# A change to a kernel

A Trainium2 kernel in Tile for eight cores. Each change is traced through the code before it is run; then its result is given, and at the end why.

## The inputs

From the reference program:

~~~python
kernel_name = 'mk_prb_d1_jaxref_r8_4c99b2'
~~~

The reference program's inputs, by name, type and shape, before any split over the cores:

~~~text
L0_attn_x: bfloat16 [8, 512, 128]
L0_attn_ln_w: bfloat16 [128]
L0_attn_ln_b: bfloat16 [128]
L0_attn_uv_w: bfloat16 [640, 128]
L0_attn_uv_b: bfloat16 [640]
L0_attn_gamma: bfloat16 [2, 128]
L0_attn_beta: bfloat16 [2, 128]
L0_attn_w: bfloat16 [127]
L0_attn_o_w: bfloat16 [128, 256]
L0_attn_o_b: bfloat16 [128]
L0_ffn_W_router: bfloat16 [128, 8]
L0_ffn_W_up: bfloat16 [8, 128, 512]
L0_ffn_W_down: bfloat16 [8, 512, 128]
L0_ffn_W_sh_up: bfloat16 [128, 512]
L0_ffn_W_sh_down: bfloat16 [512, 128]
~~~

## The kernel

This version passes the check below.

~~~python
import numpy as np
import ml_dtypes
import concourse.bass as bass
from concourse import mybir
BF = mybir.dt.bfloat16
F32 = mybir.dt.float32
ACT = mybir.ActivationFunctionType
ALU = mybir.AluOpType
ALL8 = ("core_a", "core_b", "hbm")
INV_FREQ = (
    "0000803fe5cf933fd5b0aa3f501cc53fa99ee33ff46c034096c4174044422f40c2624a4021b6694061f1864061d49b4000f3b340"
    "58cdcf4055f7ef40e68d0a4100002041dfc338410a5d5541646376412a438e413148a441bcb5bd41d612db4172fbfc41d5111242"
    "b9ad284279c94242c0ef604257e0814295fa95426031ad420000c842d6f4e642265a05431efe1943f4d331433e5a4d432b236d43"
    "c5eb8843271d9e434a96b64327d9d243d87bf343d8950c446d5822443b793b44b77d584400007a4406599044b0b0a644a67dc044"
    "f148de4467580045fb351445b7262b4571a44545dc3b6445b8c78345672d98454ebbaf4588eeca458957ea45934e0746"
)
def input_shard_spec():
    return {"L0_attn_x": (ALL8, None, None)}
def host_constants():
    inv = np.frombuffer(bytes.fromhex(INV_FREQ), dtype="<f4")
    pos = np.arange(512, dtype=np.float32)
    ang = (pos[:, None] * inv[None, :]).astype(np.float32).astype(np.float64)
    sin, cos = np.sin(ang).T, np.cos(ang).T
    c = np.concatenate([cos, cos], 0)
    s = np.concatenate([-sin, sin], 0)
    ident = np.eye(128)
    perm = np.roll(np.eye(128), 64, axis=1)
    return np.concatenate([ident, perm, c, s], 1).astype(ml_dtypes.bfloat16)
ENG = mybir.EngineType
def kernel(tc, ins, outs):
    nc = tc.nc
    x = ins["L0_attn_x"]
    out = outs[0]
    w_in = ins["L0_attn_w"]
    const = nc.inline_tensor(host_constants(), name="host_consts")
    rext = nc.dram_tensor("rext", [1024], BF)
    eps = 1e-5
    inv_s = float(1.0 / np.sqrt(128.0))
    with (
        tc.sbuf_pool(name="w", bufs=1) as wp,
        tc.sbuf_pool(name="a", bufs=1) as ap,
        tc.sbuf_pool(name="h", bufs=8) as hp,
        tc.psum_pool(name="pacc", bufs=1) as pacc,
    ):
        pools = {}
        def sb(shape, dt=BF, name=None, pool=ap):
            return pool.tile(shape, dt, name=name)
        def ps(shape, dt=F32, name=None):
            return pools["now"].tile(shape, dt, name=name, tag="w")
        with tc.manual_schedule(engines={ENG.PE, ENG.Activation, ENG.DVE, ENG.Pool, ENG.SP}):
            x_sb = sb([128, 4, 128], name="x_sb")
            nc.sync.dma_start(out=x_sb[:, 0:2, :].rearrange("p c d -> p (c d)"), in_=x[0, 0:256].rearrange("(p c) d -> p (c d)", c=2))
            nc.scalar.dma_start(out=x_sb[:, 2:4, :], in_=x[0, 256:512].rearrange("(c p) d -> p c d", c=2))
            wr = wp.tile([128, 8], BF, name="wr")
            nc.scalar.dma_start(out=wr[:], in_=ins["L0_ffn_W_router"][:, :])
            cols = wp.tile([128, 11], BF, name="cols")
            nc.scalar.dma_start(out=cols[:, 9:10], in_=ins["L0_attn_ln_w"][:].unsqueeze(1))
            nc.gpsimd.dma_start(out=cols[:, 10:11], in_=ins["L0_attn_ln_b"][:].unsqueeze(1))
            nc.scalar.preload_act_table(ACT.Silu)
            cst = wp.tile([128, 1280], BF, name="cst")
            nc.sync.dma_start(out=cst[:, 0:256], in_=const[:, 0:256])
            ident, perm = cst[:, 0:128], cst[:, 128:256]
            uvw = wp.tile([128, 5, 128], BF, name="uvw")
            nc.sync.dma_start(out=uvw[:], in_=ins["L0_attn_uv_w"][:, :].rearrange("(c p) h -> p c h", p=128))
            nc.sync.dma_start(out=cols[:, 0:5].unsqueeze(2), in_=bass.AP(ins["L0_attn_uv_b"], 0, [[1, 128], [128, 5], [1, 1]]), allow_slow_non_contiguous=True)
            nc.sync.dma_start(out=cols[:, 5:7].unsqueeze(2), in_=bass.AP(ins["L0_attn_gamma"], 0, [[1, 128], [128, 2], [1, 1]]), allow_slow_non_contiguous=True)
            nc.sync.dma_start(out=cols[:, 7:9].unsqueeze(2), in_=bass.AP(ins["L0_attn_beta"], 0, [[1, 128], [128, 2], [1, 1]]), allow_slow_non_contiguous=True)
            vb = wp.tile([1, 256], BF, name="vb")
            nc.sync.dma_start(out=vb[:], in_=ins["L0_attn_uv_b"][256:512].unsqueeze(0))
            nc.gpsimd.dma_start(out=rext[0:321].unsqueeze(1), in_=bass.AP(w_in, 0, [[0, 321], [1, 1]]))
            nc.sync.dma_start(out=bass.AP(rext, 321, [[127, 2], [1, 127]]), in_=bass.AP(w_in, 0, [[0, 2], [1, 127]]))
            nc.gpsimd.dma_start(out=rext[575:1024].unsqueeze(1), in_=bass.AP(w_in, 126, [[0, 449], [1, 1]]))
            ow = wp.tile([128, 256], BF, name="ow")
            nc.sync.dma_start(out=ow[:], in_=ins["L0_attn_o_w"][:, :])
            wup = wp.tile([128, 9, 512], BF, name="wup")
            wdn = wp.tile([128, 9, 4, 128], BF, name="wdn")
            nc.sync.dma_start(out=cst[:, 256:1280], in_=const[:, 256:1280])
            nc.sync.dma_start(out=wup[:, 8, :], in_=ins["L0_ffn_W_sh_up"][:, :])
            nc.sync.dma_start(out=wdn[:, 8], in_=ins["L0_ffn_W_sh_down"][:, :].rearrange("(p c) d -> p c d", c=4))
            toep = wp.tile([128, 896], BF, name="toep")
            nc.sync.dma_start(out=toep[:], in_=bass.AP(rext, 0, [[1, 128], [1, 896]]))
            ob = wp.tile([128, 128], BF, name="ob")
            nc.sync.dma_start(out=ob[:], in_=bass.AP(ins["L0_attn_o_b"], 0, [[0, 128], [1, 128]]))
            for g in range(2):
                es = slice(2 * g, 2 * g + 2)
                nc.sync.dma_start(out=wup[:, es, :], in_=ins["L0_ffn_W_up"][es, :, :].rearrange("e d h -> d e h"))
                nc.sync.dma_start(out=wdn[:, es], in_=ins["L0_ffn_W_down"][es, :, :].rearrange("e (p c) d -> p e c d", c=4))
            ones = wp.tile([128, 256], BF, name="ones")
            nc.vector.memset(ones[:], 1.0)
            nones = wp.tile([128, 128], BF, name="nones")
            nc.vector.memset(nones[:], -1.0 / 128.0)
            mhalf = wp.tile([128, 4], F32, name="mhalf")
            nc.vector.memset(mhalf[:], -0.5)
            phalf = wp.tile([128, 4, 2], F32, name="phalf")
            nc.vector.memset(phalf[:], 0.5)
            banks = [pacc.tile([128, 2, 256], F32, name=f"acc{h}") for h in range(2)]
            accs = [b[:].rearrange("p k n -> p (k n)")[:, 0:256].rearrange("p (k n) -> p k n", k=2) for b in banks]
            def warm(n):
                for _ in range(n):
                    nc.tensor.matmul(accs[1], lhsT=ones[:, 0:128], rhs=ones[:], start=True, stop=True)
            early = tc.psum_pool(name="pe", bufs=6)
            pools["now"] = early.__enter__()
            warm(11)
            pxT = ps([128, 4, 128], BF, "pxT")
            for k in range(4):
                nc.tensor.transpose(pxT[:, k, :], x_sb[:, k, :], ident)
            pcm = ps([128, 8], F32, "pcm")
            nc.tensor.matmul(pcm[:], lhsT=nones[:], rhs=wr[:], start=True, stop=True)
            warm(4)
            xT = sb([128, 4, 128], name="xT")
            nc.scalar.copy(xT[:], pxT[:])
            puvb = ps([128, 2, 128], BF, "puvb")
            puv = ps([128, 4, 128], BF, "puv")
            uvT = wp.tile([128, 6, 128], BF, name="uvT")
            st = sb([128, 4, 6], F32, "st")
            mv = sb([128, 4, 2], F32, "mv")
            rr = sb([128, 2, 4], F32, "rr")
            rst = sb([128, 2, 4], F32, "rst")
            vec = wp.tile([128, 2, 11], F32, name="vec")
            cm = sb([128, 2, 8], name="cm", pool=wp)
            def stats(k):
                nc.vector.bn_stats(out=st[:, k, :], in_=x_sb[:, k, :])
            def aggr(k):
                nc.vector.bn_aggr(out=mv[:, k, :], in_=st[:, k, :])
            def var2(h):
                hs = slice(2 * h, 2 * h + 2)
                nc.vector.tensor_scalar(out=rr[:, 1, hs], in0=mv[:, hs, 1], scalar1=1.0 + eps, scalar2=eps * eps, op0=ALU.mult, op1=ALU.add)
                nc.gpsimd.tensor_tensor(out=rst[:, 1, hs], in0=rr[:, 1, hs], in1=mhalf[:, hs], op=ALU.pow)
            stats(0)
            stats(1)
            aggr(0)
            aggr(1)
            var2(0)
            stats(2)
            stats(3)
            aggr(2)
            aggr(3)
            nc.vector.tensor_copy(cm[:, 0, :], pcm[:])
            var2(1)
            nc.vector.tensor_scalar(out=rr[:, 0, :], in0=mv[:, :, 1], scalar1=eps, scalar2=None, op0=ALU.add)
            nc.gpsimd.tensor_tensor(out=rst[:, 0, :], in0=rr[:, 0, :], in1=mhalf[:], op=ALU.pow)
            nc.vector.tensor_tensor(out=cm[:, 1, :], in0=pcm[:], in1=cm[:, 0, :], op=ALU.subtract)
            x2 = sb([128, 4, 128], name="x2")
            px2 = [ps([128, 2, 128], BF, f"px2{h}") for h in range(2)]
            x2T = sb([128, 512], name="x2T")
            pr = ps([128, 48], F32, "pr")
            def x2_part(k):
                nc.vector.tensor_scalar(out=x2[:, k, :], in0=x_sb[:, k, :], scalar1=mv[:, k, 0:1], scalar2=rst[:, 1, k : k + 1], op0=ALU.subtract, op1=ALU.mult)
                nc.tensor.transpose(px2[k // 2][:, k % 2, :], x2[:, k, :], ident)
            def x2T_half(h, eng):
                o = x2T[:, 0:256].rearrange("d (p c) -> d c p", c=2) if h == 0 else x2T[:, 256:512].rearrange("d (c p) -> d c p", c=2)
                i = px2[h][:]
                if eng is nc.scalar:
                    nc.scalar.activation(o, i, ACT.Identity, bias=vec[:, 0, 10:11], scale=vec[:, 0, 9:10])
                else:
                    nc.vector.tensor_scalar(out=o, in0=i, scalar1=vec[:, 0, 9:10], scalar2=vec[:, 0, 10:11], op0=ALU.mult, op1=ALU.add)
            nc.tensor.transpose(puvb[:, 0, :], uvw[:, 4, :], ident)
            nc.tensor.transpose(puvb[:, 1, :], uvw[:, 4, :], perm)
            nc.scalar.copy(uvT[:, 4:6, :], puvb[:])
            for k in range(4):
                for j, r in enumerate((wr[:], cm[:, 0, :], cm[:, 1, :])):
                    nc.tensor.matmul(pr[:, 8 * k : 8 * k + 8], lhsT=xT[:, k, :], rhs=r, start=j == 0, stop=j == 2)
            x2_part(0)
            x2_part(1)
            nc.vector.tensor_copy(vec[:, 0, 9:11], cols[:, 9:11])
            x2T_half(0, nc.scalar)
            for k in range(4):
                nc.tensor.transpose(puv[:, k, :], uvw[:, k, :], ident)
            nc.scalar.copy(uvT[:, 0:4, :], puv[:])
            x2_part(2)
            x2_part(3)
            top = sb([128, 4, 8], F32, "top")
            lg = sb([128, 4, 8], F32, "lg")
            tl = sb([128, 4, 2], F32, "tl")
            nmr = sb([128, 4], F32, "nmr")
            xn = sb([128, 4, 128], name="xn")
            nc.vector.tensor_copy(lg[:], pr[:, 0:32].rearrange("p (k e) -> p k e", k=4))
            nc.tensor.matmul(pr[:, 32:41], lhsT=perm, rhs=cols[:, 0:9], start=True, stop=True)
            warm(4)
            nc.vector.max(out=top[:, 0, :], in_=lg[:, 0, :])
            x2T_half(1, nc.vector)
            nc.vector.scalar_tensor_tensor(out=nmr[:], in0=mv[:, :, 0], scalar=-1.0, in1=rst[:, 0, :], op0=ALU.mult, op1=ALU.mult)
            for k in range(1, 4):
                nc.vector.max(out=top[:, k, :], in_=lg[:, k, :])
            nc.vector.tensor_copy(vec[:, 0, 0:9], cols[:, 0:9])
            nc.vector.tensor_tensor(out=tl[:], in0=top[:, :, 0:2], in1=rst[:, 0, :].unsqueeze(2).to_broadcast([128, 4, 2]), op=ALU.mult)
            def norm(k, eng):
                eng.tensor_scalar(out=xn[:, k, :], in0=x_sb[:, k, :], scalar1=rst[:, 0, k : k + 1], scalar2=nmr[:, k : k + 1], op0=ALU.mult, op1=ALU.add)
            norm(0, nc.gpsimd)
            norm(1, nc.gpsimd)
            nb = sb([128, 2, 512], name="nb")
            pba = [ps([128, 512], F32, "pba0")]
            pxn = ps([128, 4, 128], BF, "pxn")
            pba.append(ps([128, 512], F32, "pba1"))
            po = ps([128, 2, 128], BF, "po")
            for k in range(2):
                nc.tensor.matmul(pba[k][:], lhsT=uvT[:, 4 + k, :], rhs=x2T[:], start=True, stop=True)
            for k in range(2):
                nc.tensor.transpose(po[:, k, :], ow[:, bass.ts(k, 128)], ident)
            th = sb([128, 4, 2], F32, "th")
            nc.scalar.activation(th[:], tl[:], ACT.Tanh, scale=0.5)
            nc.vector.tensor_copy(vec[:, 1, 0:9], pr[:, 32:41])
            for k in range(2):
                nc.scalar.activation(nb[:, k, :], pba[k][:], ACT.Silu, bias=vec[:, k, 4:5])
            gb = sb([128, 2, 4], F32, "gb", wp)
            pb = sb([128, 4, 2], F32, "pb")
            psm = sb([128, 4], F32, "psm")
            pi = sb([128, 4], F32, "pi")
            cw = sb([128, 4, 2], F32, "cw")
            sq = sb([128, 4, 2], F32, "sq")
            m0 = sb([128, 4, 8], F32, "m0")
            m1 = sb([128, 4, 8], F32, "m1")
            sc = sb([128, 4, 8], name="sc")
            ra = [sb([128, 2, 512], name=f"rope{j}") for j in range(2)]
            qk = sb([128, 2, 512], name="qk")
            rope_t = cst[:, 256:1280].rearrange("p (k n) -> p k n", k=2)
            def rope_ts(j, k):
                nc.vector.tensor_scalar(out=ra[j][:, k, :], in0=nb[:, k, :], scalar1=gb[:, k, j : j + 1], scalar2=gb[:, k, 2 + j : 3 + j], op0=ALU.mult, op1=ALU.add)
            def rope_mul(j, eng):
                eng.tensor_tensor(out=ra[j][:], in0=ra[j][:], in1=rope_t, op=ALU.mult)
            def rope_add(j):
                nc.vector.tensor_tensor(out=qk[:, j, :], in0=ra[j][:, 0, :], in1=ra[j][:, 1, :], op=ALU.add)
            def masks(t):
                nc.vector.tensor_tensor(out=(m0, m1)[t][:], in0=lg[:], in1=top[:, :, t : t + 1].to_broadcast([128, 4, 8]), op=ALU.is_equal)
            def scales(h):
                ks = slice(2 * h, 2 * h + 2)
                for t, m in enumerate((m0, m1)):
                    nc.vector.tensor_tensor(out=m[:, ks, :], in0=m[:, ks, :], in1=sq[:, ks, t : t + 1].to_broadcast([128, 2, 8]), op=ALU.mult)
                nc.vector.tensor_tensor(out=sc[:, ks, :], in0=m0[:, ks, :], in1=m1[:, ks, :], op=ALU.add)
            norm(2, nc.vector)
            nc.vector.tensor_scalar(out=pb[:], in0=th[:], scalar1=0.5, scalar2=0.5, op0=ALU.mult, op1=ALU.add)
            norm(3, nc.vector)
            nc.vector.scalar_tensor_tensor(out=psm[:], in0=pb[:, :, 0], scalar=1e-6, in1=pb[:, :, 1], op0=ALU.add, op1=ALU.add)
            nc.vector.tensor_copy(gb[:], vec[:, :, 5:9])
            nc.vector.reciprocal(pi[:], psm[:])
            nc.vector.tensor_scalar(out=gb[:, :, 0:4:2], in0=vec[:, :, 5:9:2], scalar1=inv_s, scalar2=None, op0=ALU.mult)
            nc.vector.tensor_tensor(out=cw[:], in0=pb[:], in1=pi[:].unsqueeze(2).to_broadcast([128, 4, 2]), op=ALU.mult)
            for h in range(2):
                ks = slice(2 * h, 2 * h + 2)
                nc.gpsimd.tensor_tensor(out=sq[:, ks, :], in0=cw[:, ks, :], in1=phalf[:, ks, :], op=ALU.pow)
            for k in range(4):
                nc.tensor.transpose(pxn[:, k, :], xn[:, k, :], ident)
            xnT = sb([128, 512], name="xnT")
            nc.scalar.copy(xnT[:], pxn[:].rearrange("d k p -> d (k p)"))
            owT = wp.tile([128, 2, 128], BF, name="owT")
            nc.vector.tensor_copy(owT[:], po[:])
            rope_ts(0, 0)
            rope_ts(1, 0)
            masks(0)
            masks(1)
            scales(0)
            rope_ts(1, 1)
            rope_ts(0, 1)
            early.__exit__(None, None, None)
            late = tc.psum_pool(name="pl", bufs=3, reuse_waits="tile")
            pools["now"] = late.__enter__()
            v = sb([128, 4, 256], name="v")
            for g in range(2):
                nc.tensor.matmul(banks[g][:], lhsT=ones[0:1, 0:128], rhs=vb[:].unsqueeze(1).to_broadcast([1, 2, 256]), start=True, stop=False)
                for k in range(2):
                    nc.tensor.matmul(banks[g][:, k, :], lhsT=x2T[:, bass.ts(2 * g + k, 128)], rhs=uvT[:, 2:4, :], start=False, stop=k == 1)
                nc.scalar.activation(v[:, 2 * g : 2 * g + 2, :], banks[g][:], ACT.Silu)
            resid = sb([128, 4, 128], F32, "resid")
            uT = sb([128, 2, 512], name="uT")
            def project_u():
                p = ps([128, 2, 512], F32, "pu")
                for k in range(2):
                    nc.tensor.matmul(p[:, k, :], lhsT=uvT[:, k, :], rhs=x2T[:], start=True, stop=True)
                return p
            def act_u(p):
                for k in range(2):
                    nc.scalar.activation(uT[:, k, :], p[:, k, :], ACT.Silu, bias=vec[:, 0, k : k + 1])
            def down(acc, hh, e, cols=(0, 1), start=False, last=False):
                for cs in ((0, 1), (2, 3)):
                    for j, t in enumerate(cols):
                        for c in cs:
                            nc.tensor.matmul(acc[:, j, :], lhsT=hh[:, c, 128 * t : 128 * t + 128], rhs=wdn[:, e, c, :], start=start and j + c == 0, stop=last and j == len(cols) - 1 and c == 3)
            scT = sb([8, 512], name="scT")
            scb = sb([128, 8, 512], name="scb")
            xe = sb([128, 8, 512], name="xe")
            def scales_T(h, step):
                if step == 0:
                    for k in range(2):
                        nc.tensor.matmul(banks[0][0:8, h, bass.ts(k, 128)], lhsT=sc[:, 2 * h + k, :], rhs=ident, start=True, stop=True)
                else:
                    nc.scalar.copy(scT[:, 256 * h : 256 * h + 256], banks[0][0:8, h, :])
            def spread(h):
                for e in range(2):
                    nc.tensor.matmul(banks[1 - h][:, e, :], lhsT=ident[0:8, e : e + 1].to_broadcast([8, 128]), rhs=scT[:, 256 * h : 256 * h + 256], start=True, stop=True)
            def X01(h):
                cs = slice(256 * h, 256 * h + 256)
                for e in range(2):
                    nc.vector.tensor_tensor(out=xe[:, e, cs], in0=xnT[:, cs], in1=banks[1 - h][:, e, :], op=ALU.mult)
            kT = sb([128, 4, 512], name="kT")
            g_ = sb([128, 2, 512], name="g_")
            mines = [sb([128, 2, 128], name="mine0")] + [sb([128, 1, 128], name=f"mine{h}") for h in (1, 2)]
            residb = sb([128, 1, 128], F32, "residb")
            units = [(0, 0, 256), (1, 0, 256), (0, 256, 256), (1, 256, 256)] + [(e, 0, 256) for e in range(2, 8)]
            units += [(e, 256, 256) for e in range(2, 6)] + [(e, t, 128) for t in (256, 384) for e in (6, 7)]
            units += [(8, 0, 256), (8, 256, 256)]
            hhs = {}
            pas = []
            def U(i, later=False, act=True, dummies=0, parts=(slice(0, 4),)):
                e, t0, n = units[i]
                p = ps([128, 4, n], F32, "pup")
                r = hp.tile([128, 4, n], BF, name="r", tag="r")
                hh = hp.tile([128, 4, n], BF, name="hh", tag="hh")
                for _ in range(dummies):
                    nc.tensor.matmul(p[:, 0, :], lhsT=ones[:, 0:128], rhs=ones[:, 0:n], start=True, stop=True)
                for c in range(4):
                    nc.tensor.matmul(p[:, c, :], lhsT=wup[:, e, c:512:4], rhs=xe[:, e, t0 : t0 + n] if e < 8 else xnT[:, t0 : t0 + n], start=True, stop=True)
                hhs[i] = hh
                def square(eng=nc.vector, part=None):
                    for cs in parts if part is None else parts[part : part + 1]:
                        if eng is None:
                            nc.scalar.activation(r[:, cs, :], p[:, cs, :], ACT.Relu)
                        else:
                            eng.tensor_tensor(out=hh[:, cs, :], in0=r[:, cs, :], in1=r[:, cs, :], op=ALU.mult)
                if act:
                    square(None)
                if not later:
                    square()
                return square
            def D(i, acc=None, cols=None, **kw):
                e, t0, n = units[i]
                down(accs[t0 // 256] if acc is None else acc, hhs[i], e, range(n // 128) if cols is None else cols, **kw)
            pqs = []
            def PS(g):
                p = ps([128, 2, 512], F32, "pq")
                for k in range(2):
                    nc.tensor.matmul(p[:, k, :], lhsT=qk[:, 1, bass.ts(2 * g + k, 128)], rhs=qk[:, 0, :], start=True, stop=True)
                b = hp.tile([128, 2, 512], BF, name="bk", tag="r")
                for k in range(2):
                    c = 2 * g + k
                    nc.vector.tensor_tensor(out=b[:, k, :], in0=p[:, k, :], in1=toep[:, 128 * c : 128 * c + 512][:, ::-1], op=ALU.add)
                pqs.append(b)
            rks = {}
            def PK(g, eng, step):
                if step == 0:
                    rks[g] = hp.tile([128, 2, 512], BF, name="rk", tag="r")
                    nc.scalar.activation(rks[g][:], pqs[g][:], ACT.Relu)
                else:
                    eng.tensor_tensor(out=kT[:, 2 * g : 2 * g + 2, :], in0=rks[g][:], in1=rks[g][:], op=ALU.mult)
            def A(c, es=(0, 1)):
                if c == 0:
                    pas.append(ps([128, 2, 512], F32, "pa"))
                for e in es:
                    nc.tensor.matmul(pas[0][:, e, :], lhsT=v[:, c, bass.ts(e, 128)], rhs=kT[:, c, :], start=c == 0, stop=c == 3)
            as_ = sb([128, 2, 512], name="as_")
            def G(step):
                if step == 0:
                    nc.scalar.copy(as_[:], pas[0][:])
                else:
                    nc.vector.tensor_tensor(out=g_[:], in0=as_[:], in1=uT[:], op=ALU.mult)
            def O(h, acc, cols=(0, 1)):
                for j, t in enumerate(cols):
                    for e in range(2):
                        g = g_[:, e, t:256:2] if h == 0 else g_[:, e, 256 + 128 * t : 384 + 128 * t]
                        nc.tensor.matmul(acc[:, j, :], lhsT=g, rhs=owT[:, e, :], start=False, stop=False)
            def X(e):
                nc.gpsimd.tensor_tensor(out=xe[:, e, :], in0=xnT[:], in1=scb[:, e, :], op=ALU.mult)
            def add(o, a, b):
                nc.vector.tensor_tensor(out=o, in0=a, in1=b, op=ALU.add)
            rope_mul(1, nc.gpsimd)
            scales(1)
            sq18 = U(18, later=True, act=False)
            scales_T(0, 0)
            scales_T(0, 1)
            sq18(None)
            sq19 = U(19, later=True, act=False)
            spread(0)
            scales_T(1, 0)
            scales_T(1, 1)
            for e in range(2, 8):
                nc.sync.dma_start(out=scb[:, e, :], in_=scT[e : e + 1, :].unsqueeze(1).to_broadcast([1, 128, 512]))
            for g in range(2, 4):
                es = slice(2 * g, 2 * g + 2)
                nc.sync.dma_start(out=wup[:, es, :], in_=ins["L0_ffn_W_up"][es, :, :].rearrange("e d h -> d e h"))
                nc.sync.dma_start(out=wdn[:, es], in_=ins["L0_ffn_W_down"][es, :, :].rearrange("e (p c) d -> p e c d", c=4))
            sq19(None)
            X01(0)
            rope_mul(0, nc.vector)
            sq0 = U(0, later=True, dummies=4)
            spread(1)
            rope_add(0)
            rope_add(1)
            X01(1)
            sq18(nc.gpsimd)
            sq19(nc.gpsimd)
            for e in range(2, 8):
                X(e)
            for a, b in ((x_sb[:], xn[:]), (resid[:], ob[:].unsqueeze(1).to_broadcast([128, 4, 128]))):
                nc.gpsimd.tensor_tensor(out=resid[:], in0=a, in1=b, op=ALU.add)
            sq1 = U(1, later=True)
            PS(0)
            sq0()
            sq1()
            U(2)
            PK(0, nc.vector, 0)
            PK(0, nc.vector, 1)
            D(18, start=True)
            PS(1)
            U(3)
            act_u(project_u())
            PK(1, nc.vector, 0)
            PK(1, nc.vector, 1)
            D(0)
            D(1)
            D(19, start=True)
            A(0)
            A(1)
            D(2)
            U(4)
            D(3)
            U(5)
            A(2)
            A(3)
            G(0)
            G(1)
            D(4)
            U(6)
            D(5)
            U(7)
            for i in range(8, 13):
                square = U(i, later=True)
                if i == 8:
                    O(0, accs[0])
                    O(1, accs[1], (0,))
                D(i - 2, last=i - 2 == 9)
                if i == 11:
                    add(mines[0][:], accs[0], resid[:, 0:2, :])
                square()
            U(13)
            D(11)
            U(14)
            U(15)
            D(12)
            U(16)
            D(13, accs[1], (0,))
            square = U(17, later=True, parts=(slice(0, 2), slice(2, 4)))
            D(14, accs[1])
            D(15, accs[1], last=True)
            add(mines[1][:], accs[1][:, 0:1, :], resid[:, 2:3, :])
            square(part=0)
            square(part=1)
            add(residb[:], accs[1][:, 1:2, :], resid[:, 3:4, :])
            D(13, accs[0], (1,), start=True)
            O(1, accs[0], (1,))
            D(16, accs[0])
            D(17, accs[0], last=True)
            add(mines[2][:], accs[0][:, 0:1, :], residb[:])
            late.__exit__(None, None, None)
        spans = (
            (0, 256, mines[0][:], nc.sync),
            (256, 384, mines[1][:], nc.sync),
            (384, 448, mines[2][0:64], nc.scalar),
            (448, 512, mines[2][64:128], nc.sync),
        )
        got = [ap.tile([128, (b - a) // 16 * 128], BF, name=f"got{a}") for a, b, _, _ in spans]
        with tc.collective(replica_groups=[list(range(8))], shared_outs=[g[:] for g in got], sems=len(spans)) as cc:
            for j, (_, _, src, _) in enumerate(spans):
                cc.remote_dma_broadcast_einops(got[j][:], src.rearrange("p c d -> p (c d)"), remote_sem=cc.sems[j], repeat="R (q c) f -> S (R q) (c f)", sizes={"q": 16})
            for j in range(len(spans)):
                cc.wait_inc(cc.sems[j], 16, acquire=[got[j][:]])
        for j, (a, b, _, queue) in enumerate(spans):
            queue.dma_start(out=out[:, a:b, :].rearrange("r (q c) d -> r q (c d)", q=16), in_=got[j][:])
~~~

## The check

Each version is built for the chip and then run in the instruction-level simulator with its race detector on. The run must end, and the outputs must be finite and agree with the reference within bounds. A version can fail by a data race, a semaphore race, a deadlock, NaN or inf, wrong values, a read of memory that it has not written, or a refusal by the build. The simulator fills memory that was never written with NaN and refuses most reads of bytes that still belong to an earlier tile. Tile gives a tile its slot at its first write; tiles of one tag take their slots in the order in which the code first writes them, while other ready work may be reordered; a deadlock over slots is found when the kernel is built.

## Change 1, to the kernel above

~~~diff
--- before.py
+++ after.py
@@ -1,3 +1,4 @@
+import re
 import numpy as np
 import ml_dtypes
 import concourse.bass as bass
@@ -77,14 +78,20 @@
             nc.sync.dma_start(out=cst[:, 256:1280], in_=const[:, 256:1280])
             nc.sync.dma_start(out=wup[:, 8, :], in_=ins["L0_ffn_W_sh_up"][:, :])
             nc.sync.dma_start(out=wdn[:, 8], in_=ins["L0_ffn_W_sh_down"][:, :].rearrange("(p c) d -> p c d", c=4))
+            def load_up(g):
+                es = slice(2 * g, 2 * g + 2)
+                nc.sync.dma_start(out=wup[:, es, :], in_=ins["L0_ffn_W_up"][es, :, :].rearrange("e d h -> d e h"))
+            def load_down(g):
+                es = slice(2 * g, 2 * g + 2)
+                nc.sync.dma_start(out=wdn[:, es], in_=ins["L0_ffn_W_down"][es, :, :].rearrange("e (p c) d -> p e c d", c=4))
+            load_up(0)
             toep = wp.tile([128, 896], BF, name="toep")
             nc.sync.dma_start(out=toep[:], in_=bass.AP(rext, 0, [[1, 128], [1, 896]]))
             ob = wp.tile([128, 128], BF, name="ob")
             nc.sync.dma_start(out=ob[:], in_=bass.AP(ins["L0_attn_o_b"], 0, [[0, 128], [1, 128]]))
-            for g in range(2):
-                es = slice(2 * g, 2 * g + 2)
-                nc.sync.dma_start(out=wup[:, es, :], in_=ins["L0_ffn_W_up"][es, :, :].rearrange("e d h -> d e h"))
-                nc.sync.dma_start(out=wdn[:, es], in_=ins["L0_ffn_W_down"][es, :, :].rearrange("e (p c) d -> p e c d", c=4))
+            load_down(0)
+            load_up(1)
+            load_down(1)
             ones = wp.tile([128, 256], BF, name="ones")
             nc.vector.memset(ones[:], 1.0)
             nones = wp.tile([128, 128], BF, name="nones")
@@ -176,7 +183,8 @@
             xn = sb([128, 4, 128], name="xn")
             nc.vector.tensor_copy(lg[:], pr[:, 0:32].rearrange("p (k e) -> p k e", k=4))
             nc.tensor.matmul(pr[:, 32:41], lhsT=perm, rhs=cols[:, 0:9], start=True, stop=True)
-            warm(4)
+            for g in range(2):
+                nc.tensor.matmul(banks[g][:], lhsT=ones[0:1, 0:128], rhs=vb[:].unsqueeze(1).to_broadcast([1, 2, 256]), start=True, stop=False)
             nc.vector.max(out=top[:, 0, :], in_=lg[:, 0, :])
             x2T_half(1, nc.vector)
             nc.vector.scalar_tensor_tensor(out=nmr[:], in0=mv[:, :, 0], scalar=-1.0, in1=rst[:, 0, :], op0=ALU.mult, op1=ALU.mult)
@@ -252,203 +260,156 @@
             rope_ts(1, 1)
             rope_ts(0, 1)
             early.__exit__(None, None, None)
-            late = tc.psum_pool(name="pl", bufs=3, reuse_waits="tile")
+            late = tc.psum_pool(name="pl", bufs=1, reuse_waits="tile")
             pools["now"] = late.__enter__()
             v = sb([128, 4, 256], name="v")
             for g in range(2):
-                nc.tensor.matmul(banks[g][:], lhsT=ones[0:1, 0:128], rhs=vb[:].unsqueeze(1).to_broadcast([1, 2, 256]), start=True, stop=False)
                 for k in range(2):
                     nc.tensor.matmul(banks[g][:, k, :], lhsT=x2T[:, bass.ts(2 * g + k, 128)], rhs=uvT[:, 2:4, :], start=False, stop=k == 1)
-                nc.scalar.activation(v[:, 2 * g : 2 * g + 2, :], banks[g][:], ACT.Silu)
             resid = sb([128, 4, 128], F32, "resid")
             uT = sb([128, 2, 512], name="uT")
-            def project_u():
-                p = ps([128, 2, 512], F32, "pu")
-                for k in range(2):
-                    nc.tensor.matmul(p[:, k, :], lhsT=uvT[:, k, :], rhs=x2T[:], start=True, stop=True)
-                return p
-            def act_u(p):
-                for k in range(2):
-                    nc.scalar.activation(uT[:, k, :], p[:, k, :], ACT.Silu, bias=vec[:, 0, k : k + 1])
-            def down(acc, hh, e, cols=(0, 1), start=False, last=False):
-                for cs in ((0, 1), (2, 3)):
-                    for j, t in enumerate(cols):
-                        for c in cs:
-                            nc.tensor.matmul(acc[:, j, :], lhsT=hh[:, c, 128 * t : 128 * t + 128], rhs=wdn[:, e, c, :], start=start and j + c == 0, stop=last and j == len(cols) - 1 and c == 3)
             scT = sb([8, 512], name="scT")
             scb = sb([128, 8, 512], name="scb")
             xe = sb([128, 8, 512], name="xe")
-            def scales_T(h, step):
-                if step == 0:
-                    for k in range(2):
-                        nc.tensor.matmul(banks[0][0:8, h, bass.ts(k, 128)], lhsT=sc[:, 2 * h + k, :], rhs=ident, start=True, stop=True)
-                else:
-                    nc.scalar.copy(scT[:, 256 * h : 256 * h + 256], banks[0][0:8, h, :])
-            def spread(h):
-                for e in range(2):
-                    nc.tensor.matmul(banks[1 - h][:, e, :], lhsT=ident[0:8, e : e + 1].to_broadcast([8, 128]), rhs=scT[:, 256 * h : 256 * h + 256], start=True, stop=True)
-            def X01(h):
-                cs = slice(256 * h, 256 * h + 256)
-                for e in range(2):
-                    nc.vector.tensor_tensor(out=xe[:, e, cs], in0=xnT[:, cs], in1=banks[1 - h][:, e, :], op=ALU.mult)
             kT = sb([128, 4, 512], name="kT")
+            as_ = sb([128, 2, 512], name="as_")
             g_ = sb([128, 2, 512], name="g_")
             mines = [sb([128, 2, 128], name="mine0")] + [sb([128, 1, 128], name=f"mine{h}") for h in (1, 2)]
             residb = sb([128, 1, 128], F32, "residb")
             units = [(0, 0, 256), (1, 0, 256), (0, 256, 256), (1, 256, 256)] + [(e, 0, 256) for e in range(2, 8)]
             units += [(e, 256, 256) for e in range(2, 6)] + [(e, t, 128) for t in (256, 384) for e in (6, 7)]
             units += [(8, 0, 256), (8, 256, 256)]
-            hhs = {}
-            pas = []
-            def U(i, later=False, act=True, dummies=0, parts=(slice(0, 4),)):
-                e, t0, n = units[i]
-                p = ps([128, 4, n], F32, "pup")
-                r = hp.tile([128, 4, n], BF, name="r", tag="r")
-                hh = hp.tile([128, 4, n], BF, name="hh", tag="hh")
-                for _ in range(dummies):
-                    nc.tensor.matmul(p[:, 0, :], lhsT=ones[:, 0:128], rhs=ones[:, 0:n], start=True, stop=True)
-                for c in range(4):
-                    nc.tensor.matmul(p[:, c, :], lhsT=wup[:, e, c:512:4], rhs=xe[:, e, t0 : t0 + n] if e < 8 else xnT[:, t0 : t0 + n], start=True, stop=True)
-                hhs[i] = hh
-                def square(eng=nc.vector, part=None):
-                    for cs in parts if part is None else parts[part : part + 1]:
-                        if eng is None:
-                            nc.scalar.activation(r[:, cs, :], p[:, cs, :], ACT.Relu)
-                        else:
-                            eng.tensor_tensor(out=hh[:, cs, :], in0=r[:, cs, :], in1=r[:, cs, :], op=ALU.mult)
-                if act:
-                    square(None)
-                if not later:
-                    square()
-                return square
-            def D(i, acc=None, cols=None, **kw):
-                e, t0, n = units[i]
-                down(accs[t0 // 256] if acc is None else acc, hhs[i], e, range(n // 128) if cols is None else cols, **kw)
-            pqs = []
-            def PS(g):
-                p = ps([128, 2, 512], F32, "pq")
-                for k in range(2):
-                    nc.tensor.matmul(p[:, k, :], lhsT=qk[:, 1, bass.ts(2 * g + k, 128)], rhs=qk[:, 0, :], start=True, stop=True)
-                b = hp.tile([128, 2, 512], BF, name="bk", tag="r")
-                for k in range(2):
-                    c = 2 * g + k
-                    nc.vector.tensor_tensor(out=b[:, k, :], in0=p[:, k, :], in1=toep[:, 128 * c : 128 * c + 512][:, ::-1], op=ALU.add)
-                pqs.append(b)
-            rks = {}
-            def PK(g, eng, step):
-                if step == 0:
-                    rks[g] = hp.tile([128, 2, 512], BF, name="rk", tag="r")
-                    nc.scalar.activation(rks[g][:], pqs[g][:], ACT.Relu)
-                else:
-                    eng.tensor_tensor(out=kT[:, 2 * g : 2 * g + 2, :], in0=rks[g][:], in1=rks[g][:], op=ALU.mult)
-            def A(c, es=(0, 1)):
-                if c == 0:
-                    pas.append(ps([128, 2, 512], F32, "pa"))
-                for e in es:
-                    nc.tensor.matmul(pas[0][:, e, :], lhsT=v[:, c, bass.ts(e, 128)], rhs=kT[:, c, :], start=c == 0, stop=c == 3)
-            as_ = sb([128, 2, 512], name="as_")
-            def G(step):
-                if step == 0:
-                    nc.scalar.copy(as_[:], pas[0][:])
-                else:
-                    nc.vector.tensor_tensor(out=g_[:], in0=as_[:], in1=uT[:], op=ALU.mult)
-            def O(h, acc, cols=(0, 1)):
+            p, r, hh = {}, {}, {}
+            mul, relu = ALU.mult, ACT.Relu
+            def psum(name, shape, slot):
+                p[name] = pools["now"].tile(shape, F32, name=f"p{name}", tag=f"w{slot}")
+                return p[name]
+            def down(acc, i, cols=None, start=False, last=False):
+                cols = range(units[i][2] // 128) if cols is None else cols
+                for cs in ((0, 1), (2, 3)):
+                    for j, t in enumerate(cols):
+                        for c in cs:
+                            nc.tensor.matmul(acc[:, j, :], lhsT=hh[i][:, c, 128 * t : 128 * t + 128], rhs=wdn[:, units[i][0], c, :], start=start and j + c == 0, stop=last and j == len(cols) - 1 and c == 3)
+            def out_proj(acc, h, cols, last=False):
                 for j, t in enumerate(cols):
                     for e in range(2):
                         g = g_[:, e, t:256:2] if h == 0 else g_[:, e, 256 + 128 * t : 384 + 128 * t]
-                        nc.tensor.matmul(acc[:, j, :], lhsT=g, rhs=owT[:, e, :], start=False, stop=False)
-            def X(e):
-                nc.gpsimd.tensor_tensor(out=xe[:, e, :], in0=xnT[:], in1=scb[:, e, :], op=ALU.mult)
-            def add(o, a, b):
-                nc.vector.tensor_tensor(out=o, in0=a, in1=b, op=ALU.add)
-            rope_mul(1, nc.gpsimd)
+                        nc.tensor.matmul(acc[:, j, :], lhsT=g, rhs=owT[:, e, :], start=False, stop=last and j == len(cols) - 1 and e == 1)
+            def op_T(i, eng, slot, last):
+                for k in range(2):
+                    nc.tensor.matmul(banks[0][0:8, i, bass.ts(k, 128)], lhsT=sc[:, 2 * i + k, :], rhs=ident, start=True, stop=True)
+            copied = []
+            def op_C(i, eng, slot, last):
+                o, src = scT[:, 256 * i : 256 * i + 256], banks[0][0:8, i, :]
+                if eng is nc.scalar:
+                    nc.scalar.copy(o, src)
+                else:
+                    nc.vector.tensor_copy(o, src)
+                copied.append(i)
+                if len(copied) == 2:
+                    for e in range(8):
+                        nc.sync.dma_start(out=scb[:, e, :], in_=scT[e : e + 1, :].unsqueeze(1).to_broadcast([1, 128, 512]))
+                    for g in (2, 3):
+                        load_up(g)
+                        load_down(g)
+            def op_V(i, eng, slot, last):
+                nc.scalar.activation(v[:, 2 * i : 2 * i + 2, :], banks[i][:], ACT.Silu)
+            def op_X(e, eng, slot, last):
+                eng.tensor_tensor(out=xe[:, e, :], in0=xnT[:], in1=scb[:, e, :], op=mul)
+            def op_U(i, eng, slot, last):
+                e, t0, n = units[i]
+                src = xe[:, e, t0 : t0 + n] if 2 <= e < 8 else xnT[:, t0 : t0 + n]
+                psum(i, [128, 4, n], slot)
+                for c in range(4):
+                    nc.tensor.matmul(p[i][:, c, :], lhsT=wup[:, e, c:512:4], rhs=src, start=True, stop=True)
+            def op_r(i, eng, slot, last):
+                e, _, n = units[i]
+                r[i] = sb([128, 4, n], name=f"r{i}")
+                if eng is nc.vector:
+                    eng.tensor_scalar(out=r[i][:], in0=p[i][:], scalar1=0.0, scalar2=None, op0=ALU.max)
+                    return
+                for cs in (slice(0, 2), slice(2, 4)) if i == 17 else (slice(0, 4),):
+                    nc.scalar.activation(r[i][:, cs, :], p[i][:, cs, :], relu)
+            def op_t(i, eng, slot, last):
+                e, t0, n = units[i]
+                eng.tensor_tensor(out=r[i][:], in0=r[i][:], in1=scb[:, e, t0 : t0 + n].unsqueeze(1).to_broadcast([128, 4, n]), op=mul)
+            def op_h(i, eng, slot, last):
+                hh[i] = sb([128, 4, units[i][2]], name=f"hh{i}")
+                for cs in (slice(0, 2), slice(2, 4)) if i == 17 else (slice(0, 4),):
+                    eng.tensor_tensor(out=hh[i][:, cs, :], in0=r[i][:, cs, :], in1=r[i][:, cs, :], op=mul)
+            def op_D(i, eng, slot, last):
+                if i == 13 and slot == "a":
+                    down(accs[1], 13, (0,))
+                elif i == 13:
+                    down(accs[0], 13, (1,), start=True)
+                elif i in (16, 17):
+                    down(accs[0], i, last=last)
+                else:
+                    down(accs[units[i][1] // 256], i, start=i in (18, 19), last=last)
+            def op_rope(j, eng, slot, last):
+                eng.tensor_tensor(out=ra[j][:], in0=ra[j][:], in1=rope_t, op=mul)
+            def op_qk(j, eng, slot, last):
+                nc.vector.tensor_tensor(out=qk[:, j, :], in0=ra[j][:, 0, :], in1=ra[j][:, 1, :], op=ALU.add)
+            def op_PU(_, eng, slot, last):
+                psum("u", [128, 2, 512], slot)
+                for k in range(2):
+                    nc.tensor.matmul(p["u"][:, k, :], lhsT=uvT[:, k, :], rhs=x2T[:], start=True, stop=True)
+            def op_au(_, eng, slot, last):
+                for k in range(2):
+                    nc.scalar.activation(uT[:, k, :], p["u"][:, k, :], ACT.Silu, bias=vec[:, 0, k : k + 1])
+            bk = [sb([128, 2, 512], name=f"bk{g}") for g in range(2)]
+            rk = [sb([128, 2, 512], name=f"rk{g}") for g in range(2)]
+            def op_PS(g, eng, slot, last):
+                psum(f"s{g}", [128, 2, 512], slot)
+                for k in range(2):
+                    nc.tensor.matmul(p[f"s{g}"][:, k, :], lhsT=qk[:, 1, bass.ts(2 * g + k, 128)], rhs=qk[:, 0, :], start=True, stop=True)
+            def op_bk(g, eng, slot, last):
+                for k in range(2):
+                    c = 2 * g + k
+                    nc.vector.tensor_tensor(out=bk[g][:, k, :], in0=p[f"s{g}"][:, k, :], in1=toep[:, 128 * c : 128 * c + 512][:, ::-1], op=ALU.add)
+            def op_rk(g, eng, slot, last):
+                nc.scalar.activation(rk[g][:], bk[g][:], relu)
+            def op_kT(g, eng, slot, last):
+                eng.tensor_tensor(out=kT[:, 2 * g : 2 * g + 2, :], in0=rk[g][:], in1=rk[g][:], op=mul)
+            def op_A(c, eng, slot, last):
+                if c == 0:
+                    psum("a", [128, 2, 512], slot)
+                for e in range(2):
+                    nc.tensor.matmul(p["a"][:, e, :], lhsT=v[:, c, bass.ts(e, 128)], rhs=kT[:, c, :], start=c == 0, stop=c == 3)
+            def op_G(i, eng, slot, last):
+                if i == 0:
+                    nc.scalar.copy(as_[:], p["a"][:])
+                else:
+                    nc.vector.tensor_tensor(out=g_[:], in0=as_[:], in1=uT[:], op=mul)
+            def op_O(i, eng, slot, last):
+                if i == 0:
+                    out_proj(accs[0], 0, (0, 1), last)
+                elif slot == "a":
+                    out_proj(accs[1], 1, (0,))
+                else:
+                    out_proj(accs[0], 1, (1,), last)
+            def op_res(i, eng, slot, last):
+                a, b = ((x_sb[:], xn[:]), (resid[:], ob[:].unsqueeze(1).to_broadcast([128, 4, 128])))[i]
+                nc.gpsimd.tensor_tensor(out=resid[:], in0=a, in1=b, op=ALU.add)
+            def op_mine(i, eng, slot, last):
+                a, b = ((accs[0], resid[:, 0:2, :]), (accs[1][:, 0:1, :], resid[:, 2:3, :]), (accs[0][:, 0:1, :], residb[:]))[i]
+                nc.vector.tensor_tensor(out=mines[i][:], in0=a, in1=b, op=ALU.add)
+            def op_residb(_, eng, slot, last):
+                nc.vector.tensor_tensor(out=residb[:], in0=accs[1][:, 1:2, :], in1=resid[:, 3:4, :], op=ALU.add)
             scales(1)
-            sq18 = U(18, later=True, act=False)
-            scales_T(0, 0)
-            scales_T(0, 1)
-            sq18(None)
-            sq19 = U(19, later=True, act=False)
-            spread(0)
-            scales_T(1, 0)
-            scales_T(1, 1)
-            for e in range(2, 8):
-                nc.sync.dma_start(out=scb[:, e, :], in_=scT[e : e + 1, :].unsqueeze(1).to_broadcast([1, 128, 512]))
-            for g in range(2, 4):
-                es = slice(2 * g, 2 * g + 2)
-                nc.sync.dma_start(out=wup[:, es, :], in_=ins["L0_ffn_W_up"][es, :, :].rearrange("e d h -> d e h"))
-                nc.sync.dma_start(out=wdn[:, es], in_=ins["L0_ffn_W_down"][es, :, :].rearrange("e (p c) d -> p e c d", c=4))
-            sq19(None)
-            X01(0)
-            rope_mul(0, nc.vector)
-            sq0 = U(0, later=True, dummies=4)
-            spread(1)
-            rope_add(0)
-            rope_add(1)
-            X01(1)
-            sq18(nc.gpsimd)
-            sq19(nc.gpsimd)
-            for e in range(2, 8):
-                X(e)
-            for a, b in ((x_sb[:], xn[:]), (resid[:], ob[:].unsqueeze(1).to_broadcast([128, 4, 128]))):
-                nc.gpsimd.tensor_tensor(out=resid[:], in0=a, in1=b, op=ALU.add)
-            sq1 = U(1, later=True)
-            PS(0)
-            sq0()
-            sq1()
-            U(2)
-            PK(0, nc.vector, 0)
-            PK(0, nc.vector, 1)
-            D(18, start=True)
-            PS(1)
-            U(3)
-            act_u(project_u())
-            PK(1, nc.vector, 0)
-            PK(1, nc.vector, 1)
-            D(0)
-            D(1)
-            D(19, start=True)
-            A(0)
-            A(1)
-            D(2)
-            U(4)
-            D(3)
-            U(5)
-            A(2)
-            A(3)
-            G(0)
-            G(1)
-            D(4)
-            U(6)
-            D(5)
-            U(7)
-            for i in range(8, 13):
-                square = U(i, later=True)
-                if i == 8:
-                    O(0, accs[0])
-                    O(1, accs[1], (0,))
-                D(i - 2, last=i - 2 == 9)
-                if i == 11:
-                    add(mines[0][:], accs[0], resid[:, 0:2, :])
-                square()
-            U(13)
-            D(11)
-            U(14)
-            U(15)
-            D(12)
-            U(16)
-            D(13, accs[1], (0,))
-            square = U(17, later=True, parts=(slice(0, 2), slice(2, 4)))
-            D(14, accs[1])
-            D(15, accs[1], last=True)
-            add(mines[1][:], accs[1][:, 0:1, :], resid[:, 2:3, :])
-            square(part=0)
-            square(part=1)
-            add(residb[:], accs[1][:, 1:2, :], resid[:, 3:4, :])
-            D(13, accs[0], (1,), start=True)
-            O(1, accs[0], (1,))
-            D(16, accs[0])
-            D(17, accs[0], last=True)
-            add(mines[2][:], accs[0][:, 0:1, :], residb[:])
+            plan = """
+            V1/a U19/p0 rope0/g V0/a r19/a rope1/v U0/p1 T0/p U18/p2 T1/p C0/a qk1/v r18/v h18/v PU/p0 C1/a r0/a au/a U1/p1 U3/p2
+            qk0/v r1/a U2/p0 r3/a D18/p h19/g t0/v h0/v PS0/p1 t1/g D19/p X2/v r2/a U10/p2 bk0/v U4/p0 D0/p X4/g X3/v h1/v U5/p1
+            r10/a PS1/p2 r4/a r5/a X6/g D1/p X5/v X7/v rk0/a h4/v U7/p0 r7/a t3/g D4/p bk1/v U6/p1 U9/p2 h5/v r6/a D5/p U11/p0
+            kT0/v h7/v A0/p1 D7/p rk1/a r9/v res0/g A1/p kT1/v U8/p2 h6/v A2/p t2/v r11/a U13/p0 h10/g r8/a h9/v h8/v A3/p U16/p2
+            G0/a h11/g D6/p D8/p U14/p1 G1/v r13/a r14/a D9/p res1/g r16/a O0/p! U12/p0 r12/a U15/p1 U17/p2 mine0/v h2/g h14/v
+            O1a/p h3/v h13/v D11/p D3/p r17/a r15/a h16/g h17/v D14/p D2/p h15/g h12/v D10/p D12/p D13a/p D15/p! mine1/v residb/v
+            D13b/p O1b/p D16/p D17/p! mine2/v
+            """
+            kinds = {f[3:]: fn for f, fn in locals().items() if f.startswith("op_")}
+            engines = {"p": nc.tensor, "a": nc.scalar, "v": nc.vector, "g": nc.gpsimd}
+            for kind, index, part, eng, slot, end in re.findall(r"(T|C|V|X|U|rope|res(?=\d)|residb|r|t|h|D|qk|PU|au|PS|bk|kT|A|G|O|rk|mine)(\d*)([ab]?)/([pavg])(\d?)(!?)", plan):
+                kinds[kind](int(index or 0), engines[eng], part or slot, bool(end))
             late.__exit__(None, None, None)
         spans = (
             (0, 256, mines[0][:], nc.sync),
~~~

### Trace

1. The hunks, in the diff's order.
 - `import re` is added.
 - `load_up(g)`/`load_down(g)` replace the loop over g. They move `load_up(0)` ahead of the `toep` DMA. They touch wup/wdn rows 0 to 3 on the sync queue.
 - `warm(4)` becomes the two bias matmuls into `banks[g]`, which leave the V section.
 - `late` goes from `bufs=3` with tag "w" to `bufs=1` with tags w0, w1, w2.
 - The hp tiles "r" and "hh" become `r{i}`, `hh{i}`, `bk{g}`, `rk{g}` in pool `ap`.
 - Experts 0 and 1 no longer use `spread`/`X01`. They use xnT unscaled and an added `op_t` multiply by scb, and the scb DMAs run over `range(8)`.
 - A string `plan`, parsed by a regex, now sets the order.

2. The DMA move. `load_up(0)` writes `wup[:, 0:2, :]`, disjoint from toep, rext and ob. toep still follows the three rext writes in program order. Rows 4 to 7 are loaded in `op_C` when `len(copied) == 2`, before any U or D of experts 4 to 7. Closed.

3. The early bias. Both `matmul(banks[g][:], ..., start=True, stop=False)` read `ones` and `vb`, whose writers are earlier lines. Does anything write banks between this and `start=False` on `banks[g][:, k, :]`? The remaining `warm` calls are both earlier. pba, pxn and po come from `early`, so their banks are live together with the pacc banks and are distinct. The written bits of all 512 columns stay set, and x2T @ uvT adds onto the bias. Closed by the absence of a later warm between those lines.

4. PSUM space. Two pacc banks plus three tags. `[128, 4, 256]` F32 is 4096 bytes, two banks; `[128, 2, 512]` is the same; units 14 to 17 take 2048. So 2 + 3·2 = 8 banks. The first tile of each tag (U19, U0, U18) already has the full size. A matmul covers 256, 128 or 512 columns inside one bank. The early pool's six one-bank slots end before `late` starts, and its last readers, such as the `xnT` and `owT` copies, are earlier lines. It fits.

5. SBUF. The hp tiles held 16·2048 = 32768 bytes. Now r and hh each take 16·2048 + 4·1024 = 36864, and bk and rk take 8192: 81920 in all. The wp tiles are near 29 KiB. The other ap tiles, with got's 8192, scb 8192, xe 8192 and kT 4096, are near 57 KiB. The total is below 170 KiB; the Trainium skill's SBUF page gives about 208 usable. Closed.

6. Parsing. Does `r` swallow longer kinds? For `rk0/a`, `r` then needs `/` but meets k, so the match backtracks to `rk`. `residb` fails `res(?=\d)` and takes its own alternative. `kT0` matches at k. `D13a/p` gives part "a"; `O0/p!` gives end "!". `part or slot` passes "a" to `op_D` and `op_O`. `locals()` is the comprehension's outermost iterable, so it is the kernel's own scope, and all 23 kinds have an `op_` function. Rebinding `p` and `r` disturbs no earlier closure. Closed.

7. Slots, one buffer each: must a reader follow the next writer in the plan?
 - w0: U19, r19, PU, au, U2, r2, U4, r4, U7, r7, U11, r11, U13, r13, U12, r12.
 - w1: U0, r0, U1, r1, PS0, bk0, U5, r5, U6, r6, A0..A3, G0, U14, r14, U15, r15.
 - w2: U18, r18, U3, r3, U10, r10, PS1, bk1, U9, r9, U8, r8, U16, r16, U17, r17.

 Every reader stands before the next first write in the tag, and every dependency points backwards in program order. No cycle on the in-order queues is visible.

8. Producers before consumers. Units 4 to 9 are experts 2 to 7, units 10 to 13 are experts 2 to 5 at token 256, and 14 to 17 are (6,256), (7,256), (6,384), (7,384). X2 precedes U10 and U4; X3 precedes U5 and U11; X4 precedes U6 and U12; X5 precedes U7 and U13; X6 precedes U8, U16 and U14; X7 precedes U9, U15 and U17. qk1 and qk0 precede PS0. kT0 precedes A0, and kT1 precedes A2. G1 follows au. Each of 20 units has one U, r and h; t0, t1, t3 and t2 stand after their r and before their h. h12, h15 and h10 precede D12, D15 and D10. Nothing unwritten is read.

9. Banks 0 and 1 after V. V0 reads `banks[0]` before T0 writes it in the plan. T0 and T1 write rows 0:8 with `start=True`, which clears bits and not data, as the Trainium skill's PSUM page states, so T1 keeps T0's columns. Can C0 on ScalarE collide with T1 in the same bank? T1 is traced before C0, and Tile serializes same-bank pairs of two engines in one tensor, so C0 waits. D18 with `start=True` follows C1; D19 follows V1. Closed.

10. Accumulation. accs[0] gets D18, D0, D1, D4, D5, D7, D6, D8, D9 and O0: the shared expert, eight experts and the projection, once each. mine0 follows O0. accs[1] gets D19, O1a, D11, D3, D14, D2, D10, D12, D13a and D15. Its column 1 thus lacks expert 5, expert 6, expert 7 and the projection. These go to accs[0] column 0 through D13b (`start=True`, after mine0), O1b, D16 and D17, and mine2 adds residb. D18's first matmul alone has start; column 1 finds cleared bits and overwrites. The sums are complete.

11. Values. The old code formed relu(W·(s·x))². The new one forms (s·relu(W·x))². s is a `pow` of a non-negative weight with 0.5, or zero where the mask is zero, so the two agree up to bf16 rounding. `op_t` reads `scb[:, e, t0 : t0 + n]`, and rows 0 and 1 are now written by `for e in range(8)`. The in-place multiply has identical input and output patterns.

12. Operand legality. The GpSimd entries are rope0, h19, t1, X4, X6, t3, res0, res1, h10, h11, h2, h16 and h15; all operands are in SBUF, so the no-PSUM rule holds. r18 and r9 on VectorE have one PSUM input and an SBUF output. All two-input VectorE operands start at partition 0. `hp` is left with no tile; nothing printed makes that an error.

13. Weighing. No step left a fault. The riskiest new access is the shared banks[0] with T1 between T0 and C0, closed by same-bank serialization and by `start=True` keeping data. Next is the single buffer per tag, closed by the reader order in step 7. What remains is an unseen builder check or an overlooked ordering. The forecast is a pass.

Verdict before the run: it passes the check (chance of passing: 86 in 100).

### Result

The version passed the check.

## Why change 1 passed

A near version read memory that it had not written, or went out of bounds:

~~~text
concourse.bass_interp.WorkerFailure: Worker process crashed during simulation: 1 (exit code 1), 2 (exit code 1), 3 (exit code 1), 4 (exit code 1), 5 (exit code 1), 6 (exit code 1), 7 (exit code 1), 8 (exit code 1)
Worker 1 raised RuntimeError: Attempt to read data for sbuf tensor sc_282 (id: 46) accessed memory that's uninitialized
(The other workers' errors are in this exception's `raised`, and on stderr.)
~~~

From that version to this one:

~~~diff
--- before.py
+++ after.py
@@ -397,4 +397,5 @@
             def op_residb(_, eng, slot, last):
                 nc.vector.tensor_tensor(out=residb[:], in0=accs[1][:, 1:2, :], in1=resid[:, 3:4, :], op=ALU.add)
+            scales(1)
             plan = """
             V1/a U19/p0 rope0/g V0/a r19/a rope1/v U0/p1 T0/p U18/p2 T1/p C0/a qk1/v r18/v h18/v PU/p0 C1/a r0/a au/a U1/p1 U3/p2
~~~

The place where the near version breaks is the second half of `sc`. In `scales(h)` the slice is `ks = slice(2 * h, 2 * h + 2)`, so `scales(0)`, called before the pool switch, fills `sc[:, 0:2, :]` only, and `sc[:, 2:4, :]` has `scales(1)` as its only writer.

The plan's `T1/p` calls `op_T` with index 1. It reads `lhsT=sc[:, 2 * i + k, :]` for k = 0 and 1, which is rows 2 and 3. `C1` then copies that PSUM result into `scT[:, 256:512]`. The DMAs issued once `len(copied) == 2` broadcast it into `scb`, which the `X` and `t` entries use.

The plan string has no entry for scales, so the order rests on the plain call `scales(1)`, which stands before the string is parsed. In the change it survives as an unchanged line between the new `op_` functions and `plan`.

The near version differs by that one line. Its run stopped with `sbuf tensor sc_282` as "uninitialized"; the message does not name the reader, but in the code only `T1` reads the rows left without a writer. The rule that decides is the check's: a version fails by a read of memory that it has not written. The code supplies the missing writer.

On a chip. No chip run of this version is shown, and a pass in the simulator leaves that open.

The trace in hindsight. The forecast was right. Steps 7 to 10 carry it: the reader order per slot, the producers, the shared `banks[0]`, and the accumulation sums all recount against the plan. Step 8 decided the question of unwritten reads, but its list omits `sc`, `scT` and the kept call `scales(1)`, the one line whose loss is shown to fail; "Nothing unwritten is read" holds, yet was not proved for `sc`. Step 13 named `banks[0]` as the riskiest access instead. The pass settles, in the simulator, the open doubt in step 13 about an unseen builder check or an overlooked ordering. It also settles that `hp` without a tile is accepted.

To carry over. When a block of direct calls is replaced by a table that drives the work, check that every old call whose result is still read is either in the table or still written out, and that each half of a tile filled by separate calls keeps its writer before the first read.
